# A change to a kernel

A Trainium2 kernel in raw Bass. Each change is traced through the code before it is run; then its result is given, and at the end why.

## The inputs

The reference program's inputs, by name, type and shape:

~~~text
x: float32 [6250, 128]
src: int32 [100000]
dst: int32 [100000]
L0_gnn_W: float32 [128, 128]
L0_gnn_att_src: float32 [8, 16]
L0_gnn_att_dst: float32 [8, 16]
L0_gnn_bias: float32 [128]
L0_gnn_bn_gamma: float32 [128]
L0_gnn_bn_beta: float32 [128]
L1_gnn_W: float32 [128, 128]
L1_gnn_b: float32 [128]
L1_gnn_gamma: float32 [128]
L1_gnn_beta: float32 [128]
L2_gnn_W_pre: float32 [256, 128]
L2_gnn_b_pre: float32 [128]
L2_gnn_W_post: float32 [1664, 128]
L2_gnn_b_post: float32 [128]
L2_gnn_W_lin: float32 [128, 128]
L2_gnn_b_lin: float32 [128]
L2_gnn_gamma: float32 [128]
L2_gnn_beta: float32 [128]
L3_gnn_W_l: float32 [128, 128]
L3_gnn_b_l: float32 [128]
L3_gnn_W_r: float32 [128, 128]
L3_gnn_b_r: float32 [128]
L3_gnn_att: float32 [128]
L3_gnn_bias: float32 [128]
~~~

## The kernel

This version passes the check below. Parts that the changes do not touch are left out, as marked.

~~~python
import concourse.bass as bass
from concourse import mybir
from contextlib import ExitStack
import math
F32, I32, BF16 = mybir.dt.float32, mybir.dt.int32, mybir.dt.bfloat16
ALU, ACT, AX = mybir.AluOpType, mybir.ActivationFunctionType, mybir.AxisListType
P = 128
D = 128
N = 6250
E = 100000
TILES = -(-N // P)
LAST = N - (TILES - 1) * P
# ... lines 13 to 17 left out
STEPS = GROUPS * GROUP
IT = -(-(STEPS + GROUP) // P)
SPAD = IT * P
SLOTS = GROUP * P
BIG = 1e38
HEADS, HF = 8, 16
LN_EPS = BN_EPS = STD_EPS = 1e-5
SOFTMAX_EPS = 1e-16
SLOPE = 0.2
AVG_LOG = math.log(17.0)
SRC_ROWS = 125
SRC_COLS = E // SRC_ROWS
PICKS = -(-CHUNKS // GROUP)
PICKED = PICKS * GROUP
RING = 16
COUNTED = GROUP
COUNTS = SRC_COLS // COUNTED
CH = 4
NCH = -(-TILES // CH)
PNA_PARTS = 13
# ... lines 38 to 43 stand in the diff
        g[name] = ctx.enter_context(nc.sbuf_tensor(name, shape, dt))
    g["gathered"] = [ctx.enter_context(nc.semaphore(f"gathered{b}")) for b in range(4)]
    g["rows_gathered"] = [16 * IT, 0, 0, 0]
    g["picked"] = [ctx.enter_context(nc.semaphore(f"picked{r}")) for r in range(4)]
    sb("eye", [P, P], F32)
    sb("iota_row", [P, P], F32)
    sb("iota_col", [P, 1], F32)
    sb("ones", [P, P], F32)
    sb("mhalf", [P, P], F32)
    sb("loc", [P, SPAD], F32)
    sb("src_idx", [P, SPAD], I32)
    sb("chunk_src", [P, PICKED], I32)
    sb("rows", [65, SPAD], I32)
    g["tile_row"], g["slot_row"] = g["rows"][0:1, :], g["rows"][32:33, :]
    g["batch_row"] = g["rows"][64:65, 0:GROUPS]
    sb("rs_out", [P, TILES], F32)
    sb("cnt", [P, TILES], F32)
    sb("X", [P, TILES, D], F32)
    sb("end_idx", [P, TILES], I32)
    sb("norms", [P, 6], F32)
# ... lines 64 to 67 left out
    sb("W2", [D, 2 * D], F32)
# ... lines 69 to 71 left out
    sb("W3", [D, 2 * D + 1], F32)
    sb("b3", [P, 2 * D + 1], F32)
# ... lines 74 to 92 left out
def wait(eng, sem, value):
    if isinstance(value, int) and value <= 0:
        return
    eng.wait_ge(sem, value)
# ... lines 97 to 141 left out
def build_steps(nc, g, x, src, dst, w, H0, XPA, lo_f, hi_f):
    with ExitStack() as ctx:
        def sb(name, shape, dt):
            return ctx.enter_context(nc.sbuf_tensor(name, shape, dt))
        sem = Semaphores(nc, g, "")
        CN = 3
# ... lines 148 to 161 left out
        before = sb("before", [P, IT, SPAD], BF16)
# ... lines 163 to 192 left out
        HT = sb("HT", [P, 2, CN * P], F32)
# ... lines 194 to 209 left out
        weight_loads = [
# ... lines 211 to 213 left out
            (g["W2"][:, 0:D], w["L2_gnn_W_pre"][D:2 * D, :]), (g["W2"][:, D:2 * D], w["L2_gnn_W_pre"][0:D, :]),
            (g["b_pre"][:], w["L2_gnn_b_pre"].partition_broadcast(P)),
            (g["W3"][:, 0:D], w["L3_gnn_W_l"]), (g["W3"][:, D + 1:2 * D + 1], w["L3_gnn_W_r"]),
            (g["b3"][:, 0:D], w["L3_gnn_b_l"].partition_broadcast(P)),
            (g["b3"][:, D + 1:2 * D + 1], w["L3_gnn_b_r"].partition_broadcast(P)),
# ... lines 219 to 264 left out
        def piece(c):
            return slice(c * XCN * CN, (c + 1) * XCN * CN)
        def own_tiles(j):
            return slice(j * CN, min((j + 1) * CN, TILES))
        def own_width(j):
            return min((j + 1) * CN, TILES) - j * CN
        def root_tiles(i):
            return slice(i * RT, min((i + 1) * RT, TILES))
        with nc.Block() as block:
            @block.gpsimd
            def _(pool):
# ... lines 276 to 290 left out
                def root(i):
                    rows = rstd[:, root_tiles(i)]
                    pool.wait_ge(n_var, i + 1)
                    pool.tensor_scalar(rows, row_mv[:, root_tiles(i), 1], 1.0, LN_EPS, ALU.mult, ALU.add).then_inc(n_scaled, 1)
                    pool.wait_ge(n_scaled, i + 1)
                    pool.tensor_tensor(rows, rows, g["mhalf"][:, 0:rows.shape[1]], ALU.pow).then_inc(n_root, 1)
# ... lines 297 to 363 left out
            def _(act):
# ... lines 365 to 373 left out
                def columns_of(j):
                    act.wait_ge(n_turned, j + 1)
                    wait(act, n_product, j - 1)
                    cols = slice(0, own_width(j) * P)
                    nc.scalar.copy(HT[:, j % 2, cols], ps_t[:, j % 2, cols]).then_inc(n_ht, 1)
                def products_of(j):
                    act.wait_ge(n_product, j + 1)
                    nc.scalar.copy(XPA[:, own_tiles(j), :], (ps_p, ps_o)[j % 2][:, 0:own_width(j) * NC0].rearrange("p (u n) -> p u n", n=NC0)).then_inc(n_xpa, 1)
                act.wait_ge(w_turned, 1)
                nc.scalar.copy(WT[:], ps_t[:, 0, 0:P]).then_inc(wt_in, 1)
                act.wait_ge(w_product, 1)
                nc.scalar.copy(g["W0"][:, D:NC0], ps_t[:, 2, 0:2 * HEADS]).then_inc(w_done, 1)
                for j in range(NCN + 2):
# ... lines 387 to 390 left out
                    if j >= 2:
                        products_of(j - 2)
# ... lines 393 to 395 left out
            def _(dve):
# ... lines 397 to 461 left out
                then(V.tensor_tensor(tile_c[:], iota_p[:], chunk_f[:], ALU.subtract))
                then(V.tensor_scalar(tile_c[:], tile_c[:], float(TILES - 1), float(P), ALU.min, ALU.mult))
                for h in range(2):
                    cols = slice(h * HALF, (h + 1) * HALF)
                    ins = V.tensor_tensor(tile_f[:, cols], iota_s[0:1, cols], ps_c[0:1, h, 0:HALF], ALU.subtract)
# ... lines 467 to 487 left out
                V.tensor_tensor(locp[:], ef[:, :, P:2 * P], V_tile, ALU.subtract).then_inc(turned, 1)
# ... lines 489 to 503 left out
                def cols(k):
                    return slice(k * P, (k + 1) * P)
                for k in range(IT):
                    dve.wait_ge(edges_turned, k + 1)
                    wide = slice(k * P, min((k + 1) * P, PICKED))
# ... lines 509 to 533 left out
            def _(pe):
# ... lines 535 to 551 left out
                def project(j):
                    pe.wait_ge(n_ht, j + 1)
                    wait(pe, n_xpa, j - 1)
                    for u in range(own_width(j)):
                        ins = nc.tensor.matmul((ps_p, ps_o)[j % 2][:, u * NC0:(u + 1) * NC0], HT[:, j % 2, u * P:(u + 1) * P],
# ... lines 557 to 591 left out
def per_feature(v, tiles=TILES):
    return v.unsqueeze(1).to_broadcast([P, tiles, v.shape[1]])
class ResidualNorm:
    def __init__(self, nc, g, ctx, name, norm, ch, products, rows_ring, residual=True):
        self.nc, self.g, self.ch, self.residual = nc, g, ch, residual
        self.n = -(-TILES // ch)
        self.R = rows_ring
        def sb(n, shape, dt=F32):
            return ctx.enter_context(nc.sbuf_tensor(name + n, shape, dt))
# ... lines 601 to 612 left out
        self.H = sb("H", [P, rows_ring, ch, D])
        self.TB = ctx.enter_context(nc.psum_tensor(name + "TB", [P, 2, 512], F32))
        self.TP = None
        if products:
            self.HT = sb("HT", [P, 2, ch, P])
# ... lines 618 to 621 left out
        self.col_mean = sem("col_mean")
        self.col_var = sem("col_var")
        self.col_root = sem("col_root")
        self.col_step = sem("col_step")
        self.col_ready = sem("col_ready")
        self.applied = sem("applied")
        self.tb_done = sem("tb_done")
        self.x_in = sem("x_in")
        self.row_stats = sem("row_stats")
        self.row_var = sem("row_var")
        self.scaled = sem("scaled")
        self.root = sem("root")
        self.nmr_done = sem("nmr_done")
        self.h_done = sem("h_done")
        self.xh_done = sem("xh_done")
        self.turned = sem("turned")
        self.ht_in = sem("ht_in")
        self.product = sem("product")
        self.taken = sem("taken")
    def tiles(self, j):
# ... lines 642 to 647 stand in the diff
        act.wait_ge(self.ut_turned, j + 1)
        self.nc.scalar.activation(self.UT[:, self.cols(j)], self.TB[:, j % 2, 0:self.width(j) * P], ACT.Identity,
                                  bias=bias).then_inc(self.ut_in, 1)
    def column_stats(self, dve, j):
        lo = j * self.ch * P
        dve.wait_ge(self.ut_in, j + 1)
        self.nc.vector.bn_stats(self.cs[:, j, :], self.UT[:, lo:min(N, lo + self.ch * P)]).then_inc(self.col_stats, 1)
    def column_scale(self, dve):
        V = self.nc.vector
        dve.wait_ge(self.col_stats, self.n)
        V.bn_aggr(self.cmv[:], self.cs[:].rearrange("p k s -> p (k s)")).then_inc(self.col_mean, 1)
        dve.wait_ge(self.col_root, 1)
        V.tensor_tensor(self.scl[:], self.ccol[:], self.gamma, ALU.mult).then_inc(self.col_step, 1)
        dve.wait_ge(self.col_step, 1)
        V.scalar_tensor_tensor(self.shf[:], self.cmv[:, 0:1], -1.0, self.scl[:], ALU.mult, ALU.mult).then_inc(self.col_step, 1)
        dve.wait_ge(self.col_step, 2)
        V.tensor_tensor(self.shf[:], self.shf[:], self.beta, ALU.add).then_inc(self.col_ready, 1)
    def column_root(self, pool):
        pool.wait_ge(self.col_mean, 1)
        pool.tensor_scalar(self.ccol[:], self.cmv[:, 1:2], 1.0, BN_EPS, ALU.mult, ALU.add).then_inc(self.col_var, 1)
# ... lines 668 to 673 left out
    def back(self, pe, j, rows=None):
        pe.wait_ge(self.applied, j + 1)
        wait(pe, self.x_in, j - 1)
        for u in range(self.width(j)):
            t = j * self.ch + u
            out, column = self.TB[:, j % 2, u * P:(u + 1) * P], self.UT[:, t * P:(t + 1) * P]
            if rows is None:
                ins = self.nc.tensor.transpose(out, column, self.g["eye"][:])
            else:
                self.nc.tensor.matmul(out, column, self.g["eye"][:], start=True, stop=False)
                ins = self.nc.tensor.matmul(out, self.g["eye"][:], rows[:, t, :], start=False, stop=True)
# ... lines 685 to 689 left out
    def statistics(self, dve, j):
        V = self.nc.vector
        t0 = j * self.ch
# ... lines 693 to 710 left out
    def normalise(self, act, j):
        act.wait_ge(self.nmr_done, j + 1)
        if self.residual:
            wait(act, self.xh_done, j - self.R + 1)
        wait(act, self.turned if self.TP is not None else self.taken, j - self.R + 1)
        for u in range(self.width(j)):
            t = j * self.ch + u
            ins = self.nc.scalar.activation(self.H[:, j % self.R, u, :], self.g["X"][:, t, :], ACT.Relu,
                                            bias=self.nmr[:, t:t + 1], scale=self.rstd[:, t:t + 1])
        ins.then_inc(self.h_done, 1)
    def add_rows(self, pool, j):
        X = self.g["X"][:, self.tiles(j), :]
        pool.wait_ge(self.h_done, j + 1)
        pool.tensor_tensor(X, X, self.H[:, j % self.R, 0:self.width(j), :], ALU.add).then_inc(self.xh_done, 1)
    def turn(self, pe, j):
        pe.wait_ge(self.h_done, j + 1)
        wait(pe, self.ht_in, j - 1)
        for u in range(self.width(j)):
            ins = self.nc.tensor.transpose(self.TP[:, j % 2, u * P:(u + 1) * P], self.H[:, j % self.R, u, :], self.g["eye"][:])
        ins.then_inc(self.turned, 1)
# ... lines 731 to 737 stand in the diff
    def __init__(self, eng, sem, before):
        self.eng, self.sem, self.n = eng, sem, before
    def then(self, ins):
        ins.then_inc(self.sem, 1)
        self.n = self.n + 1
        self.eng.wait_ge(self.sem, self.n)
def gather_step(g, pool, table, out, step, gathered):
    pool.indirect_dma_start(out=out, out_offset=None, in_=table,
                            in_offset=bass.IndirectOffsetOnAxis(ap=g["src_idx"][:, step:step + 1], axis=0)).then_inc(gathered, 16)
def onehot_rows(nodes, loc, k):
    return (nodes[:].unsqueeze(1).to_broadcast([P, GROUP, P]),
            loc[:, bass.ds(k * GROUP, GROUP)].unsqueeze(2).to_broadcast([P, GROUP, P]))
def gat_pass(nc, g, table, XPA, ACC, lo_f, hi_f):
    heads, hd, AC = HEADS, HF, ACC.shape[2]
    own_slope, destination = XPA[:, :, D:D + heads], XPA[:, :, D + heads:D + 2 * heads]
    WC = D + heads
    ROWS = GROUP * heads
    CHANGES = GROUP + 2
    with ExitStack() as ctx:
        def sb(n, shape, dt=F32):
            return ctx.enter_context(nc.sbuf_tensor("e_" + n, shape, dt))
        def ps(n, shape):
            return ctx.enter_context(nc.psum_tensor("e_" + n, shape, F32))
# ... lines 761 to 765 left out
        S = sb("S", [P, 2, GROUP, P])
# ... lines 767 to 802 left out
        before, beyond = ET[0:ROWS, 192:193], ET[0:ROWS, 200:201]
# ... lines 804 to 856 left out
        with nc.Block() as block:
# ... lines 858 to 901 left out
            def _(act):
# ... lines 903 to 910 left out
                def squares(k, b, steps):
                    if steps[0] == 0:
                        nc.scalar.copy(LOC[:, b, :], g["loc"][:, bass.ds(k * GROUP, GROUP)]).then_inc(loc_in, 1)
# ... lines 914 to 921 left out
                def weights(k, b):
# ... lines 923 to 925 left out
                    nc.scalar.copy(weight, RH[:, b % 2, :, D:WC]).then_inc(p_done, 1)
                def whole_steps(k, b):
                    wait_alone(act, beyond_done, k - 1, stood)
                    nc.scalar.copy(passed[:, b % 2].rearrange("o d (h s) -> o d h s", h=heads),
# ... lines 930 to 953 left out
            def _(dve):
# ... lines 955 to 961 left out
                c.then(V.tensor_tensor(exact, destination, split[:, :, 0, :], ALU.subtract))
                c.then(V.tensor_copy(split[:, :, 1, :], exact))
                c.then(V.tensor_tensor(exact, exact, split[:, :, 1, :], ALU.subtract))
# ... lines 965 to 970 left out
                for h in range(2):
                    cols = slice(h * STEPS // 2, (h + 1) * STEPS // 2)
# ... lines 973 to 1009 left out
                def maxima(k, b):
# ... lines 1011 to 1017 left out
                    V.scalar_tensor_tensor(drop[:], MF[:, p, 0:1], before, CM[:, 0:1],
                                           ALU.add, ALU.subtract).then_inc(drop_done, 1)
                def differences(k, b):
                    p = b % 2
                    dve.wait_ge(stab_done, k + 1)
                    V.tensor_tensor(DIF[:], SC[:, p], stab, ALU.subtract).then_inc(dif_done, 1)
                    V.tensor_tensor(RH[:, p, :, WC:AC], stab.rearrange("p h s -> p s h"),
                                    has[:, bass.ds(k * GROUP, GROUP)].unsqueeze(2).to_broadcast([P, GROUP, heads]), ALU.mult)
                def weighted_rows(k, b, parts):
                    if parts[0] == 0:
                        dve.wait_ge(p_done, k + 1)
                    for part in parts:
                        steps = slice(part * GROUP // 4, (part + 1) * GROUP // 4)
# ... lines 1031 to 1039 left out
                def rescale(k, tiles):
                    dve.wait_ge(r_done, k + 1)
                    dve.wait_ge(acc_done, CHANGES * k + 1)
                    for cols in (slice(0, D), slice(D, WC)):
                        rows = ACC[:, bass.ds(tiles[0], 1), cols].rearrange("p o (h f) -> p (o h) f", h=heads)
                        V.tensor_tensor(rows, rows, R[:].unsqueeze(2).to_broadcast([P, heads, rows.shape[2]]),
# ... lines 1046 to 1172 left out
def gatv2_pass(nc, g, table, minus_xr, ACC, att):
    AC = D + 1
    HALF = GROUP // 2
    with ExitStack() as ctx:
        def sb(n, shape, dt=F32):
            return ctx.enter_context(nc.sbuf_tensor("v_" + n, shape, dt))
        sem = Semaphores(nc, g, "v_")
        G = sb("G", [P, 4, GROUP, AC + 1])
        XR = sb("XR", [P, TILES, 3, D], BF16)
# ... lines 1182 to 1189 left out
        S = sb("S", [P, 2, GROUP, P])
# ... lines 1191 to 1213 left out
        last_row, before = ROWS[0:1, 160:160 + GROUP], ROWS[0:GROUP, 192:193]
# ... lines 1215 to 1255 left out
        def half(h):
            return slice(h * HALF * P, (h + 1) * HALF * P)
        with nc.Block() as block:
# ... lines 1259 to 1302 left out
            def _(act):
                for j in range(PARTS + 1):
                    if j < PARTS:
                        tiles = slice(j * per, (j + 1) * per)
                        nc.scalar.copy(XR[:, tiles, 0, :], minus_xr[:, tiles, :]).then_inc(high_split, 1)
                    if j >= 1:
                        tiles = slice((j - 1) * per, j * per)
                        act.wait_ge(acc_done, j)
                        nc.scalar.copy(XR[:, tiles, 1, :], minus_xr[:, tiles, :]).then_inc(middle_split, 1)
# ... lines 1312 to 1320 left out
                def destinations(k, h):
                    wait_alone(act, nx_done, 2 * k + h + 1, stood)
                    wait_alone(act, lz_done, 2 * (k - 1) + h + 1, stood)
                    nc.scalar.copy(NXS[:, half(h)], NX[:]).then_inc(nxs_done, 1)
# ... lines 1325 to 1329 left out
                def weighted_rows(k, b):
                    wait_alone(act, r_done, k, stood)
                    wait_alone(act, weights_done, k + 1, stood)
                    nc.scalar.copy(PW[:], NX[:, 0:2 * GROUP]).then_inc(pw_done, 1)
# ... lines 1334 to 1353 left out
            def _(dve):
# ... lines 1355 to 1359 left out
                for j in range(PARTS + 1):
                    if j < PARTS:
                        tiles = slice(j * per, (j + 1) * per)
                        dve.wait_ge(high_split, j + 1)
                        V.tensor_tensor(minus_xr[:, tiles, :], minus_xr[:, tiles, :], XR[:, tiles, 0, :], ALU.subtract).then_inc(acc_done, 1)
                    if j >= 1:
                        tiles = slice((j - 1) * per, j * per)
                        dve.wait_ge(middle_split, j)
                        ins = V.tensor_tensor(XR[:, tiles, 2, :], minus_xr[:, tiles, :], XR[:, tiles, 1, :], ALU.subtract)
# ... lines 1369 to 1376 left out
                def larger(k, h):
# ... lines 1378 to 1380 left out
                    V.tensor_tensor(LZ[:, half(h)], GT[:, half(h)], NXS[:, half(h)], ALU.max).then_inc(lz_done, 1)
# ... lines 1382 to 1403 left out
                def maxima(k, b):
# ... lines 1405 to 1409 left out
                    V.scalar_tensor_tensor(drop[:], MF[:, c, 0:1], before, CM[:, 0:1], ALU.add, ALU.subtract).then_inc(drop_done, 1)
                    V.tensor_tensor(DIF[:], scores, CM[:], ALU.subtract).then_inc(dif_done, 1)
# ... lines 1412 to 1459 left out
            def _(pe):
                def tiles_of(k):
                    return load_tiles(nc, mybir.EngineType.PE, g["tile_row"], k * GROUP, GROUP)
                def destinations(k, b, tiles, h):
# ... lines 1464 to 1467 left out
                    for s in range(HALF):
                        step = h * HALF + s
                        for part in range(3):
                            ins = nc.tensor.matmul(NX[:, s * P:(s + 1) * P],
                                                   XR[:, bass.ds(tiles[step], 1), part, :].rearrange("p o d -> p (o d)"),
# ... lines 1473 to 1552 left out
def sum_pass(nc, g, table, ACC, w):
# ... lines 1554 to 1557 left out
    with ExitStack() as ctx:
        sem = Semaphores(nc, g, name)
        G = ctx.enter_context(nc.sbuf_tensor(name + "G", [P, RING * GROUP, AC], F32))
        S = ctx.enter_context(nc.sbuf_tensor(name + "S", [P, 2, GROUP, P], F32))
# ... lines 1562 to 1584 left out
        with nc.Block() as block:
# ... lines 1586 to 1594 left out
            def _(act):
# ... lines 1596 to 1598 left out
                for q in range(BATCHES):
# ... lines 1600 to 1602 left out
                    nc.scalar.copy(WT[:, 0:turned, :], FUSED[:, 0:turned * P].rearrange("p (u n) -> p u n", n=P)).then_inc(wt_in, 1)
                    act.wait_ge(w_product, q + 1)
                    if q == BATCHES - 1:
                        nc.scalar.activation(g["W3"][:, D:D + 1], FUSED[:, 4 * P - 3:4 * P - 2], ACT.Copy, scale=SLOPE)
                        nc.scalar.activation(g["b3"][:, D:D + 1], FUSED[:, 4 * P - 2:4 * P - 1], ACT.Copy, scale=SLOPE)
                        nc.scalar.activation(g["b_fused"][:], FUSED[:, 4 * P - 1:4 * P], ACT.Identity, bias=b_lin[:])
                    nc.scalar.copy(g["WF"][:, batch(q).start:batch(q).stop, :], FUSED[:, 0:width * D].rearrange("p (u d) -> p u d", d=D)).then_inc(w_done, 1)
# ... lines 1610 to 1640 left out
            def _(pe):
                pe.wait_ge(weights_in, 16 * 4)
                for q in range(BATCHES):
# ... lines 1644 to 1646 left out
                    if q == BATCHES - 1:
                        ins = nc.tensor.transpose(FUSED[:, len(batch(q)) * P:(len(batch(q)) + 1) * P], g["W3"][:, 0:D], g["eye"][:])
# ... lines 1649 to 1670 left out
class PnaFinish:
    def __init__(self, nc, g, ctx, XR):
        self.nc, self.g = nc, g
        flat = XR[:].rearrange("p t d -> p (t d)")
# ... lines 1675 to 1683 left out
    def ends_of_tile(self, pool, j, u, t, rows=(STEPS + 1) * P):
        pool.indirect_dma_start(out=self.LH[:, j % PNA_RING, u].rearrange("p m d -> p (m d)"), out_offset=None, in_=self.g["ends2"][0:rows, :],
                                in_offset=bass.IndirectOffsetOnAxis(ap=self.g["end_idx"][:, t:t + 1], axis=0)).then_inc(self.lh_in[j % PNA_RING], 16)
    def own_rows(self, sp, j):
        tiles = slice(j * PNA_CP, min((j + 1) * PNA_CP, TILES))
# ... lines 1689 to 1693 left out
        V = self.nc.vector
# ... lines 1695 to 1700 left out
def moments_pass(nc, g, table, extremes, ACC, fin):
    name = "m_"
    Q = 4
    PAIRS = GROUP // 2
    with ExitStack() as ctx:
        def sb(n, shape, dt=F32):
            return ctx.enter_context(nc.sbuf_tensor(name + n, shape, dt))
# ... lines 1708 to 1710 left out
        S = sb("S", [P, 2, GROUP, P])
# ... lines 1712 to 1743 left out
        stored = [[sem(f"stored{c}{q}") for q in range(PAIRS)] for c in range(2)]
# ... lines 1745 to 1758 left out
        with nc.Block() as block:
            @block.gpsimd
            def _(pool):
# ... lines 1762 to 1780 left out
                for c in range(2):
                    for q in range(PAIRS):
                        pool.wait_ge(stored[c][q], 16 * (GROUPS // 2 - 2))
# ... lines 1784 to 1786 left out
            def _(sp):
                clear_retired(g, sp)
                rows = extremes.rearrange("(s p) c -> p s c", p=P)
                def masks(k, b):
                    sp.dma_start(MS[:, b, :], g["row_start"][bass.ds(k * SLOTS, SLOTS)].partition_broadcast(P)).then_inc(masks_in[b], 16)
                def body(k, i, b):
# ... lines 1793 to 1795 left out
                    for q in range(PAIRS):
                        sp.wait_ge(xb_done, PAIRS * k + q + 1)
                        sp.dma_start(rows[:, bass.ds(k * GROUP + 2 * q + 1, 2), :], XB[:, b % 2, q]).then_inc(stored[b % 2][q], 16)
# ... lines 1799 to 1801 left out
                sp.dma_start(rows[:, 0, :], zero[:]).then_inc(zero_stored, 16)
# ... lines 1803 to 1806 left out
                for c in range(2):
                    for q in range(PAIRS):
                        sp.wait_ge(stored[c][q], 16 * (GROUPS // 2))
            @block.scalar
            def _(act):
# ... lines 1812 to 1819 left out
                def back(k, i, b):
                    for q in range(PAIRS):
                        wait_alone(act, bk_done, PAIRS * k + q + 1, stood)
                        if not (isinstance(k, int) and k < 2):
                            wait_alone(act, stored[b % 2][q], 16 * (2 * i + b // 2), stood)
                        nc.scalar.copy(XB[:, b % 2, q], BK[:, q % 2, :].rearrange("p (s c) -> p s c", s=2)).then_inc(xb_done, 1)
                def onehots(k, b):
                    nc.scalar.copy(LOC[:, b % 2, :], g["loc"][:, bass.ds(k * GROUP, GROUP)]).then_inc(loc_in, 1)
# ... lines 1828 to 1850 left out
            def _(dve):
# ... lines 1852 to 1865 left out
                def rows_of_ends():
# ... lines 1867 to 1881 left out
                    c.then(V.tensor_tensor(upto_tile[:], upto_tile[:], sums_f[:, 1, :], ALU.subtract))
# ... lines 1883 to 1908 left out
            def _(pe):
# ... lines 1910 to 1951 left out
                for m, rows in enumerate((not_later, all_ones)):
                    ins = nc.tensor.matmul(UPTO[:, m].rearrange("p c t -> p (c t)"), rows[:], digits[:].rearrange("p c t -> p (c t)"),
# ... lines 1954 to 1961 left out
def gat_to_gcn(nc, g, ACC, XPA, H0):
    with ExitStack() as ctx:
        def sb(n, shape):
            return ctx.enter_context(nc.sbuf_tensor("f0_" + n, shape, F32))
        st = ResidualNorm(nc, g, ctx, "r0_", 0, CH, False, 4)
        sem = st.sem
        T = sb("T", [P, TILES, D])
# ... lines 1969 to 1977 left out
        stored = sem("stored")
        with nc.Block() as block:
# ... lines 1980 to 1989 left out
            def _(sp):
                clear_retired(g, sp)
                rows = g["tab1"].rearrange("(t p) d -> p t d", p=P)
                for j in range(st.n):
                    sp.wait_ge(st.taken, j + 1)
                    sp.dma_start(rows[:, st.tiles(j), :], T[:, st.tiles(j), :]).then_inc(stored, 16)
                sp.wait_ge(stored, 16 * st.n)
# ... lines 1997 to 2009 left out
            def _(pe):
                for j in range(st.n):
                    wait(pe, st.ut_in, j - 1)
                    pe.wait_ge(own_scaled, j + 1)
                    for u in range(st.width(j)):
                        t = j * CH + u
# ... lines 2016 to 2022 left out
            def _(dve):
# ... lines 2024 to 2031 left out
                c.then(V.tensor_tensor(r[:], r[:], mx[:], ALU.subtract))
                c.then(V.tensor_tensor(es, es, mx[:], ALU.subtract))
# ... lines 2034 to 2039 left out
                def by_head(rows, weight, j, done):
                    heads = rows[:, st.tiles(j), 0:D].rearrange("p t (h f) -> p t h f", h=HEADS)
# ... lines 2042 to 2051 left out
                for j in range(st.n + 3):
                    if j < st.n:
                        st.add(dve, j)
                        st.statistics(dve, j)
                    if 0 <= j - 1 < st.n:
                        st.shift(dve, j - 1)
                    i = j - 3
                    if i >= 0:
                        dve.wait_ge(st.h_done, i + 1)
                        V.tensor_tensor(T[:, st.tiles(i), :], st.H[:, i % st.R, 0:st.width(i), :],
                                        g["rs_out"][:, st.tiles(i)].unsqueeze(2).to_broadcast([P, st.width(i), D]),
                                        ALU.mult).then_inc(st.taken, 1)
        sem.retire()
def gcn_to_pna(nc, g, ACC):
    with ExitStack() as ctx:
        def sb(n, shape, dt=F32):
            return ctx.enter_context(nc.sbuf_tensor("f1_" + n, shape, dt))
        st = ResidualNorm(nc, g, ctx, "r1_", 1, CH, True, 4)
        sem = st.sem
        AT = sb("AT", [P, 2, CH * P])
        HTF = sb("HTF", [P, TILES, P])
        B = sb("B", [P, TILES, D])
# ... lines 2074 to 2079 stand in the diff
        a_turned = sem("a_turned")
        at_in = sem("at_in")
        b_in = sem("b_in")
        stored = sem("stored")
        with nc.Block() as block:
            @block.gpsimd
            def _(pool):
                pool.wait_ge(counted, 2)
                for j in range(st.n):
                    rs = rs_in[:, st.tiles(j)]
                    pool.tensor_tensor(rs, rs, g["mhalf"][:, 0:st.width(j)], ALU.pow).then_inc(rs_root, 1)
                st.column_root(pool)
                for j in range(st.n + 2):
                    if j < st.n:
                        st.row_root(pool, j)
                    if j >= 2:
                        st.add_rows(pool, j - 2)
            @block.sync
            def _(sp):
                clear_retired(g, sp)
                tab2, own = (g[n].rearrange("(t p) d -> p t d", p=P) for n in ("tab2", "own2"))
                for j in range(st.n):
                    tl = st.tiles(j)
                    sp.wait_ge(st.ht_in, j + 1)
                    sp.dma_start(g["ht2"][:, st.cols(j)], HTF[:, tl, :].rearrange("p t n -> p (t n)")).then_inc(stored, 16)
                    sp.wait_ge(b_in, j + 1)
                    sp.dma_start(tab2[:, tl, :], B[:, tl, :]).then_inc(stored, 16)
                    sp.wait_ge(st.taken, j + 1)
                    sp.dma_start(own[:, tl, :], PD[:, tl, :]).then_inc(stored, 16)
                sp.wait_ge(stored, 16 * 3 * st.n)
            @block.scalar
            def _(act):
                for j in range(st.n + 1):
                    if j < st.n:
                        act.wait_ge(a_turned, j + 1)
                        wait(act, st.ut_turned, j - 1)
                        nc.scalar.copy(AT[:, j % 2, 0:st.width(j) * P], st.TP[:, j % 2, 0:st.width(j) * P]).then_inc(at_in, 1)
                    if j >= 1:
                        st.columns_in(act, j - 1, g["b1"][:])
                for j in range(st.n + 4):
                    if j < st.n:
                        st.apply(act, j)
                    if 0 <= j - 2 < st.n:
                        st.normalise(act, j - 2)
                    if 0 <= j - 3 < st.n:
                        st.turned_in(act, j - 3, HTF[:, st.tiles(j - 3), :])
# ... lines 2126 to 2132 stand in the diff
                    if j < st.n:
                        pe.wait_ge(rows_scaled, j + 1)
                        wait(pe, at_in, j - 1)
                        for u in range(st.width(j)):
                            ins = nc.tensor.transpose(st.TP[:, j % 2, u * P:(u + 1) * P], ACC[:, j * CH + u, 0:D], g["eye"][:])
                        ins.then_inc(a_turned, 1)
                    i = j - 1
                    if i >= 0:
                        pe.wait_ge(at_in, i + 1)
                        wait(pe, st.ut_in, i - 1)
                        nc.tensor.matmul(st.TB[:, i % 2, 0:st.width(i) * P], g["W1"][:], AT[:, i % 2, 0:st.width(i) * P],
                                         start=True, stop=True).then_inc(st.ut_turned, 1)
                for j in range(st.n + 3):
                    if j < st.n:
                        st.back(pe, j)
                    if 0 <= j - 2 < st.n:
                        st.turn(pe, j - 2)
                    i = j - 3
                    if i >= 0:
# ... lines 2152 to 2161 stand in the diff
                V = nc.vector
                V.tensor_copy(g["cnt"][:], ACC[:, :, D]).then_inc(counted, 1)
                V.tensor_scalar(rs_in[:], ACC[:, :, D], 1.0, None, ALU.max).then_inc(counted, 1)
                for j in range(st.n + 3):
                    if j < st.n:
                        rows = ACC[:, st.tiles(j), 0:D]
                        dve.wait_ge(rs_root, j + 1)
                        V.tensor_tensor(rows, rows, rs_in[:, st.tiles(j)].unsqueeze(2).to_broadcast([P, st.width(j), D]),
                                        ALU.mult).then_inc(rows_scaled, 1)
                    if j >= 3:
                        st.column_stats(dve, j - 3)
                st.column_scale(dve)
                for j in range(st.n + 4):
                    if j < st.n:
                        st.add(dve, j)
                        st.statistics(dve, j)
                    if 0 <= j - 1 < st.n:
# ... lines 2179 to 2186 stand in the diff
    CP = PNA_CP
    RING = PNA_RING
    PARTS = 13
    URING = 3
    with ExitStack() as ctx:
        def sb(n, shape, dt=F32):
            return ctx.enter_context(nc.sbuf_tensor("f2_" + n, shape, dt))
        st = ResidualNorm(nc, g, ctx, "r2_", 2, CP, True, 3, residual=False)
        sem = st.sem
        mean, sq, T = ACC[:, :, 0:D], ACC[:, :, D:2 * D], ACC[:, :, 0:D + 1]
        OWN, LH = fin.OWN, fin.LH
        HR = sb("HR", [P, RING, CP * P])
        M2 = sb("M2", [P, 2, CP, D])
        HP = sb("HP", [P, 2, 4, P])
        T0 = sb("T0", [P, 2, D])
        U = sb("U", [P, URING, D])
        s1, s2, has, rd = fin.s1, fin.s2, fin.has, fin.rd
        OP = ctx.enter_context(nc.psum_tensor("f2_OP", [P, 4, 512], F32))
        own_in, lh_in = fin.own_in, fin.lh_in
        hr_in = [sem(f"hr_in{b}") for b in range(RING)]
        meaned = sem("meaned")
        scaled = sem("scaled2")
        owned = sem("owned")
        squared = sem("squared")
        varied = sem("varied")
        clipped = sem("clipped")
        rooted = sem("rooted")
        lh_added = sem("lh_added")
        added = sem("added")
        p_turned = sem("p_turned")
        hp_in = sem("hp_in")
        p_product = sem("p_product")
        t0_in = sem("t0_in")
        second = sem("second")
        u_done = sem("u_done")
# ... lines 2222 to 2227 stand in the diff
                for j in range(PNA_AHEAD, st.n):
                    wait(pool, p_turned, upto[j - RING] if j >= RING else 0)
                    for u in range(st.width(j)):
                        fin.ends_of_tile(pool, j, u, j * CP + u)
                st.column_root(pool)
                for j in range(st.n):
                    st.row_root(pool, j)
            @block.sync
            def _(sp):
                clear_retired(g, sp)
                for j in range(st.n):
                    w = st.width(j)
                    if j >= RING:
                        sp.wait_ge(added, j - RING + 1)
                        sp.wait_ge(lh_added, j - RING + 1)
                        sp.wait_ge(p_product, upto[j - RING])
                        fin.own_rows(sp, j)
# ... lines 2245 to 2252 stand in the diff
                def square(j):
                    act.wait_ge(meaned, j + 1)
                    wait(act, varied, j - 1)
                    nc.scalar.activation(M2[:, j % 2, 0:st.width(j), :], mean[:, st.tiles(j), :], ACT.Square).then_inc(squared, 1)
                def root(j):
                    act.wait_ge(clipped, j + 1)
                    nc.scalar.activation(sq[:, st.tiles(j), :], sq[:, st.tiles(j), :], ACT.Sqrt).then_inc(rooted, 1)
                def parts_in(t):
                    act.wait_ge(p_turned, t + 1)
                    wait(act, p_product, t - 1)
                    nc.scalar.copy(HP[:, t % 2], st.TP[:, t % 2, :].rearrange("p (a n) -> p a n", a=4)).then_inc(hp_in, 1)
                def first_term(t):
                    act.wait_ge(p_product, t + 1)
                    wait(act, u_done, t - 1)
                    nc.scalar.copy(T0[:, t % 2], OP[:, t % 2, 0:D]).then_inc(t0_in, 1)
                def columns_in(j):
                    act.wait_ge(u_turned, upto[j])
                    nc.scalar.activation(st.UT[:, st.cols(j)], st.TB[:, j % 2, 0:st.width(j) * P], ACT.Identity,
                                         bias=g["b_fused"][:]).then_inc(st.ut_in, 1)
                for j in range(2):
                    square(j)
                    root(j)
                for t in range(TILES):
                    j = t // CP
# ... lines 2277 to 2279 left out
                    if t % CP == 0 and j + 2 < st.n:
                        square(j + 2)
                    if t % CP == 1 and j >= 2:
                        columns_in(j - 2)
                    if t % CP == 2 and j + 2 < st.n:
                        root(j + 2)
                first_term(TILES - 1)
                for j in range((TILES - 2) // CP - 1, st.n):
# ... lines 2288 to 2296 left out
            def _(pe):
                def turn(t):
                    j, u = t // CP, t % CP
# ... lines 2300 to 2307 left out
                def multiply(t):
                    j, u = t // CP, t % CP
# ... lines 2310 to 2313 left out
                    for a in range(4):
                        nc.tensor.matmul(OP[:, t % 2, 0:3 * D].rearrange("p (r d) -> p r d", r=3), HP[:, t % 2, a, :],
                                         g["WF"][:, 1 + a:PARTS:4, :], start=(a == 0), stop=False)
                    nc.tensor.matmul(OP[:, t % 2, 0:D], HR[:, j % RING, u * P:(u + 1) * P], g["WF"][:, 0, :],
                                     start=False, stop=True).then_inc(p_product, 1)
                def turn_out(t):
                    j, u = t // CP, t % CP
                    pe.wait_ge(u_done, t + 1)
                    if u == 0:
                        wait(pe, st.ut_in, j - 1)
                    nc.tensor.transpose(st.TB[:, j % 2, u * P:(u + 1) * P], U[:, t % URING], g["eye"][:]).then_inc(u_turned, 1)
                for t in range(TILES + 3):
                    if t < TILES:
                        turn(t)
                    if 0 <= t - 1 < TILES:
                        multiply(t - 1)
                    if t >= 3:
                        turn_out(t - 3)
                for j in range(st.n + 3):
                    if j < st.n:
                        st.back(pe, j)
                    if 0 <= j - 2 < st.n:
                        st.turn(pe, j - 2)
# ... lines 2337 to 2349 stand in the diff
                def by_tile(v, j):
                    return v[:, st.tiles(j)].unsqueeze(2).to_broadcast([P, st.width(j), D])
                def moments(j):
                    tl, w = st.tiles(j), st.width(j)
                    V.tensor_tensor(mean[:, tl, :], mean[:, tl, :], by_tile(rd, j), ALU.mult).then_inc(meaned, 1)
                    V.tensor_tensor(sq[:, tl, :], sq[:, tl, :], by_tile(rd, j), ALU.mult).then_inc(scaled, 1)
                    own = OWN[:, j % RING, 0:w, :]
                    dve.wait_ge(own_in[j % RING], 16 * (j // RING + 1))
                    V.tensor_tensor(own, own, by_tile(has, j), ALU.mult).then_inc(owned, 1)
                def deviations(j):
                    tl, w = st.tiles(j), st.width(j)
                    dve.wait_ge(squared, j + 1)
                    dve.wait_ge(scaled, j + 1)
                    V.tensor_tensor(sq[:, tl, :], sq[:, tl, :], M2[:, j % 2, 0:w, :], ALU.subtract).then_inc(varied, 1)
                    dve.wait_ge(owned, j + 1)
                    V.tensor_tensor(mean[:, tl, :], mean[:, tl, :], OWN[:, j % RING, 0:w, :], ALU.add).then_inc(added, 1)
                    dve.wait_ge(varied, j + 1)
                    V.tensor_scalar(sq[:, tl, :], sq[:, tl, :], 0.0, STD_EPS, ALU.max, ALU.add).then_inc(clipped, 1)
                def ends_of_runs(j):
                    w = st.width(j)
# ... lines 2370 to 2373 left out
                def other_terms(t):
                    dve.wait_ge(t0_in, t + 1)
                    V.scalar_tensor_tensor(T0[:, t % 2], OP[:, t % 2, D:2 * D], s1[:, t:t + 1], T0[:, t % 2], ALU.mult, ALU.add).then_inc(second, 1)
                    wait(dve, u_turned, t - URING + 1)
                    dve.wait_ge(second, t + 1)
                    V.scalar_tensor_tensor(U[:, t % URING], OP[:, t % 2, 2 * D:3 * D], s2[:, t:t + 1], T0[:, t % 2],
# ... lines 2380 to 2383 left out
                    ends_of_runs(j)
                for t in range(TILES):
                    j = t // CP
                    if t % CP == 0 and j + 2 < st.n:
                        moments(j + 2)
                    if t >= 1:
                        other_terms(t - 1)
                    if t % CP == 1 and j + 2 < st.n:
                        deviations(j + 2)
                        ends_of_runs(j + 2)
                    if t % CP == 2 and j >= 2:
                        st.column_stats(dve, j - 2)
                other_terms(TILES - 1)
                for j in range((TILES - 3) // CP - 1, st.n):
                    st.column_stats(dve, j)
                st.column_scale(dve)
                for j in range(st.n + 4):
                    if j < st.n:
                        st.add(dve, j)
                        st.statistics(dve, j)
# ... lines 2404 to 2416 stand in the diff
        g["loc_end"] = ctx.enter_context(nc.sbuf_tensor("loc_end", [P, SPAD], F32))
        H0 = ctx.enter_context(nc.sbuf_tensor("H0", [P, TILES, D], F32))
        XPA = ctx.enter_context(nc.sbuf_tensor("XPA", [P, TILES, D + 2 * HEADS], F32))
        lo_f = ctx.enter_context(nc.sbuf_tensor("lo_f", [SRC_ROWS, SRC_COLS], BF16))
        hi_f = ctx.enter_context(nc.sbuf_tensor("hi_f", [SRC_ROWS, SRC_COLS], BF16))
        build_steps(nc, g, w["x"], w["src"], w["dst"], w, H0, XPA, lo_f, hi_f)
        ACC = ctx.enter_context(nc.sbuf_tensor("ACC0", [P, TILES, D + 2 * HEADS], F32))
        gat_pass(nc, g, g["tab0"], XPA, ACC, lo_f, hi_f)
        gat_to_gcn(nc, g, ACC, XPA, H0)
def layer_gcn(nc, g, w):
    with ExitStack() as ctx:
        ACC = ctx.enter_context(nc.sbuf_tensor("ACC1", [P, TILES, D + 1], F32))
        sum_pass(nc, g, g["tab1"], ACC, w)
        gcn_to_pna(nc, g, ACC)
def layer_pna(nc, g, XR):
    with ExitStack() as ctx:
        ACC = ctx.enter_context(nc.sbuf_tensor("ACC2", [P, TILES, 2 * D], F32))
        fin = PnaFinish(nc, g, ctx, XR)
        moments_pass(nc, g, g["tab2"], g["ends2"], ACC, fin)
        pna_to_gatv2(nc, g, ACC, XR, fin)
def layer_gatv2(nc, g, XR, out):
    with ExitStack() as ctx:
        sem = Semaphores(nc, g, "z_")
        ACC = ctx.enter_context(nc.sbuf_tensor("ACC3", [P, TILES, D + 1], F32))
        gatv2_pass(nc, g, g["tab3"], XR, ACC, g["att"][:])
# ... lines 2442 to 2446 left out
        stored = sem("stored")
        with nc.Block() as block:
            @block.vector
            def _(dve):
# ... lines 2451 to 2455 left out
                for j in range(NCH):
                    tl = slice(j * CH, min((j + 1) * CH, TILES))
# ... lines 2458 to 2461 left out
                    else:
                        dve.wait_ge(scaled, j)
                        V.tensor_tensor(ACC[:, tl, 1:D + 1], ACC[:, tl, 1:D + 1], per_feature(g["bias3"][:], tl.stop - tl.start), ALU.add).then_inc(divided, 1)
# ... lines 2465 to 2467 left out
            def _(act):
                act.wait_ge(denominators, 2)
                for j in range(1, NCH):
                    for t in range(j * CH, min((j + 1) * CH, TILES)):
# ... lines 2472 to 2474 left out
            def _(sp):
                whole = (TILES - 1) * P
                rows = out[0:whole, :].rearrange("(t p) d -> p t d", p=P)
                for j in range(NCH - 1):
                    sp.wait_ge(out_rows, j + 1)
                    sp.dma_start(rows[:, j * CH:(j + 1) * CH, :], g["X"][:, j * CH:(j + 1) * CH, :]).then_inc(stored, 16)
                sp.wait_ge(out_rows, NCH)
                sp.dma_start(out[whole:N, :], g["X"][0:LAST, TILES - 1, :]).then_inc(stored, 16)
                sp.wait_ge(stored, 16 * NCH)
def gnn_kernel(nc, w, out):
    with ExitStack() as ctx:
# ... lines 2486 to 2488 left out
        with nc.sbuf_tensor("XR3n", [P, TILES, D], F32) as XR:
            layer_pna(nc, g, XR)
            layer_gatv2(nc, g, XR, out)
# ... lines 2492 to 2509 left out
~~~

## The check

Each version is built for the chip and then run in the instruction-level simulator with its race detector on. The run must end, and the outputs must be finite and agree with the reference within bounds. A version can fail by a data race, a semaphore race, a deadlock, NaN or inf, wrong values, a read of memory that it has not written, or a refusal by the build. The simulator fills memory that was never written with NaN and refuses most reads of bytes that still belong to an earlier tile.

## Change 1, to the kernel above

~~~diff
--- before.py
+++ after.py
@@ -38,6 +38,7 @@
 PNA_CP = 3
 PNA_RING = 5
 PNA_AHEAD = 2
+PAIR = 2
 def whole_program_tensors(nc, ctx):
     g = {"retired": None}
     def sb(name, shape, dt):
@@ -642,6 +643,10 @@
         return slice(j * self.ch, min((j + 1) * self.ch, TILES))
     def width(self, j):
         return min((j + 1) * self.ch, TILES) - j * self.ch
+    def products_of(self, j):
+        return -(-min((j + 1) * self.ch, TILES) // PAIR) if j >= 0 else 0
+    def whole_pairs(self, j):
+        return self.products_of(j) if j >= self.n - 1 else max(0, (j + 1) * self.ch // PAIR)
     def cols(self, j):
         return slice(j * self.ch * P, min((j + 1) * self.ch, TILES) * P)
     def columns_in(self, act, j, bias):
@@ -731,7 +736,7 @@
     def turned_in(self, act, j, out=None):
         act.wait_ge(self.turned, j + 1)
         if out is None:
-            wait(act, self.product, j - 1)
+            wait(act, self.product, self.products_of(j - 2))
             out = self.HT[:, j % 2, 0:self.width(j), :]
         self.nc.scalar.copy(out, self.TP[:, j % 2, 0:self.width(j) * P].rearrange("p (u n) -> p u n", n=P)).then_inc(self.ht_in, 1)
 class Count:
@@ -2074,6 +2079,8 @@
         PD = sb("PD", [P, TILES, D])
         rs_in = sb("rs_in", [P, TILES])
         OP = ctx.enter_context(nc.psum_tensor("f1_OP", [P, 2, 2, 512], F32))
+        def product_rows(i, half):
+            return OP[:, i % 2].rearrange("p b (v m d) -> p (b v) m d", v=2, m=2)[:, 0:st.width(i), half, :]
         counted = sem("counted")
         rs_root = sem("rs_root")
         rows_scaled = sem("rows_scaled")
@@ -2126,7 +2133,7 @@
                     i = j - 4
                     if i >= 0:
                         act.wait_ge(st.product, i + 1)
-                        nc.scalar.copy(B[:, st.tiles(i), :], OP[:, i % 2, 0, 0:st.width(i) * D].rearrange("p (u d) -> p u d", d=D)).then_inc(b_in, 1)
+                        nc.scalar.copy(B[:, st.tiles(i), :], product_rows(i, 0)).then_inc(b_in, 1)
             @block.tensor
             def _(pe):
                 for j in range(st.n + 1):
@@ -2152,10 +2159,9 @@
                         pe.wait_ge(st.ht_in, i + 1)
                         wait(pe, b_in, i - 1)
                         wait(pe, st.taken, i - 1)
-                        for half in range(2):
-                            for u in range(st.width(i)):
-                                ins = nc.tensor.matmul(OP[:, i % 2, half, u * D:(u + 1) * D], HTF[:, i * CH + u, :],
-                                                       g["W2"][:, half * D:(half + 1) * D], start=True, stop=True)
+                        for u in range(st.width(i)):
+                            ins = nc.tensor.matmul(OP[:, i % 2, u // 2, (u % 2) * 2 * D:(u % 2 + 1) * 2 * D], HTF[:, i * CH + u, :],
+                                                   g["W2"][:], start=True, stop=True)
                         ins.then_inc(st.product, 1)
             @block.vector
             def _(dve):
@@ -2179,8 +2185,8 @@
                         st.shift(dve, j - 1)
                     i = j - 4
                     if i >= 0:
-                        dve.wait_ge(st.product, i + 1)
-                        V.tensor_tensor(PD[:, st.tiles(i), :], OP[:, i % 2, 1, 0:st.width(i) * D].rearrange("p (u d) -> p u d", d=D),
+                        dve.wait_ge(b_in, i + 1)
+                        V.tensor_tensor(PD[:, st.tiles(i), :], product_rows(i, 1),
                                         per_feature(g["b_pre"][:], st.width(i)), ALU.add).then_inc(st.taken, 1)
         sem.retire()
 def pna_to_gatv2(nc, g, ACC, XR, fin):
@@ -2222,6 +2228,11 @@
         u_turned = sem("u_turned")
         stored = sem("stored")
         upto = [min((j + 1) * CP, TILES) for j in range(st.n)]
+        W = 2 * D + 1
+        def pairs_of(j):
+            return range(st.whole_pairs(j - 1), st.whole_pairs(j)) if 0 <= j < st.n else range(0)
+        def pair_tiles(p):
+            return slice(p * PAIR, min((p + 1) * PAIR, TILES))
         with nc.Block() as block:
             @block.gpsimd
             def _(pool):
@@ -2245,8 +2256,9 @@
                     sp.dma_start(HR[:, j % RING, 0:w * P], g["ht2"][:, st.cols(j)]).then_inc(hr_in[j % RING], 16)
                 rows = g["tab3"].rearrange("(t p) d -> p t d", p=P)
                 for j in range(st.n):
-                    sp.wait_ge(st.taken, j + 1)
-                    sp.dma_start(rows[:, st.tiles(j), :], T[:, st.tiles(j), :]).then_inc(stored, 16)
+                    tiles = slice(pair_tiles(pairs_of(j).start).start, pair_tiles(pairs_of(j).stop - 1).stop)
+                    sp.wait_ge(st.taken, pairs_of(j).stop)
+                    sp.dma_start(rows[:, tiles, :], T[:, tiles, :]).then_inc(stored, 16)
                 sp.wait_ge(stored, 16 * st.n)
             @block.scalar
             def _(act):
@@ -2337,13 +2349,12 @@
                     i = j - 3
                     if i >= 0:
                         pe.wait_ge(st.ht_in, i + 1)
-                        wait(pe, st.taken, i - 1)
-                        for u in range(st.width(i)):
-                            nc.tensor.matmul(OP[:, 2 * (i % 2), u * (D + 1):(u + 1) * (D + 1)], st.HT[:, i % 2, u, :],
-                                             g["W3"][:, 0:D + 1], start=True, stop=True)
-                            ins = nc.tensor.matmul(OP[:, 2 * (i % 2) + 1, u * D:(u + 1) * D], st.HT[:, i % 2, u, :],
-                                                   g["W3"][:, D + 1:2 * D + 1], start=True, stop=True)
-                        ins.then_inc(st.product, 1)
+                        for p in pairs_of(i):
+                            wait(pe, st.taken, p - 1)
+                            tiles = pair_tiles(p)
+                            for t in range(tiles.start, tiles.stop):
+                                ins = nc.tensor.matmul(OP[:, t % 4, 0:W], st.HT[:, t // CP % 2, t % CP, :], g["W3"][:], start=True, stop=True)
+                            ins.then_inc(st.product, 1)
             @block.vector
             def _(dve):
                 V = nc.vector
@@ -2404,13 +2415,14 @@
                     if 0 <= j - 1 < st.n:
                         st.shift(dve, j - 1)
                     i = j - 4
-                    if i >= 0:
-                        w = st.width(i)
-                        dve.wait_ge(st.product, i + 1)
-                        V.tensor_tensor(T[:, st.tiles(i), :], OP[:, 2 * (i % 2), 0:w * (D + 1)].rearrange("p (u d) -> p u d", d=D + 1),
-                                        per_feature(g["b3"][:, 0:D + 1], w), ALU.add)
-                        V.scalar_tensor_tensor(XR[:, st.tiles(i), :], OP[:, 2 * (i % 2) + 1, 0:w * D].rearrange("p (u d) -> p u d", d=D), -1.0,
-                                               per_feature(g["b3"][:, D + 1:2 * D + 1], w), ALU.mult, ALU.subtract).then_inc(st.taken, 1)
+                    for p in pairs_of(i):
+                        tiles = pair_tiles(p)
+                        w = tiles.stop - tiles.start
+                        rows = OP[:, tiles.start % 4:tiles.start % 4 + w, 0:W]
+                        dve.wait_ge(st.product, p + 1)
+                        V.tensor_tensor(T[:, tiles, :], rows[:, :, 0:D + 1], per_feature(g["b3"][:, 0:D + 1], w), ALU.add)
+                        V.scalar_tensor_tensor(XR[:, tiles, :], rows[:, :, D + 1:W], -1.0,
+                                               per_feature(g["b3"][:, D + 1:W], w), ALU.mult, ALU.subtract).then_inc(st.taken, 1)
         sem.retire()
 def layer_gat(nc, g, w):
     with ExitStack() as ctx:
~~~

### Trace

1. The hunks, in order.
- `PAIR = 2`: a new constant.
- `ResidualNorm.products_of` and `whole_pairs`: index helpers.
- `turned_in`: the wait on `product` before the copy into `HT[:, j % 2]` becomes `products_of(j - 2)`.
- `gcn_to_pna`: `product_rows`, a view of `f1_OP` [P, 2, 2, 512].
- ACT copy into `B`: reads that view, half 0.
- PE: one matmul of 256 columns per tile instead of two of 128.
- DVE: waits on `b_in` instead of `product`, reads half 1.
- `pna_to_gatv2`: `W = 257`, `pairs_of`, `pair_tiles`.
- SP: stores of `T` by pair ranges, waits on `taken` counted in pairs.
- PE: matmul of 257 columns into `OP[:, t % 4]`, `product` once per pair.
- DVE: reads `rows`, writes `T` and `XR`, `taken` once per pair.

2. Layout in `f1_OP`. For tile u the matmul writes bank `u // 2`, columns `(u % 2) * 256` to +256. The view splits 512 into v=2, m=2, d=128 and merges b with v. The strides are b 512 and v 256, so the merge is uniform and index u lands at 256u. That is bank u//2, column 256·(u%2), with `half` at +128. `W2[:, 0:D]` feeds m=0 and `W2[:, D:2D]` feeds m=1, which `B` and `PD` took before. For i=12 the width is 1 and the view has one row, in bank 0. Each output is 1 KiB inside one 2 KiB bank. Closed.

3. Does the second `start=True` in a bank harm the first tile's result? The Trainium skill's PSUM page says first_mm clears the written bits over the bank and not the data. Each matmul is a complete group with `start=True, stop=True`, on disjoint columns, so nothing accumulates afterwards. Closed.

4. Bank conflict between ACT and DVE. Previously half 0 and half 1 lay in different banks; now both engines read the same banks. The PSUM page counts read against read as a collision. Is the pair ordered? ACT: `act.wait_ge(st.product, i + 1)`, copy, `.then_inc(b_in, 1)`. DVE: `dve.wait_ge(b_in, i + 1)`. The increment sits on the copy itself, so the DVE read of group i starts after ACT's read of group i. ACT at i+1 reads parity (i+1)%2, two other banks. ACT at i+2 needs product i+3, and PE before writing i+2 does `wait(pe, st.taken, i - 1)` with i+2 in place of i, which is taken ≥ i+1, DVE's read of i. Closed by that wait. The PE write is also ordered behind ACT by `wait(pe, b_in, i - 1)`. DVE sees PE's data through ACT's wait.

5. Can DVE waiting for ACT close a cycle? At trip j DVE wants b_in j-3, from ACT trip j. ACT trip j needs `apply(j)`, `normalise(j-2)` with `nmr_done` j-1 (the shift of j-2, DVE trip j-1), `turned_in(j-3)` with turned j-2 (PE trip j-1), then product j-3 (PE trip j-1). PE trip j-1 needs, for i=j-4, taken j-5, that is DVE group j-6 at trip j-2. Its `back(j-1)` needs x_in j-2, DVE `add(j-3)`. Nothing there needs a later DVE instruction. The bodies of `apply`, `add` and `shift` are left out and unchanged. At the last trip j=16, i=12 the same holds. Closed.

6. Pair arithmetic. TILES=49, CP=3, `st.n`=17. `whole_pairs`: j=-1 gives 0, j=0 gives 1, j=1 gives 3, j=2 gives 4, j=3 gives 6, j=14 gives 22, j=15 gives 24, j=16 gives `products_of(16)`=25. So `pairs_of` is {0}, {1,2}, {3}, {4,5}, ..., {22,23}, {24}. None is empty, and pair 24 is tile 48 alone. A negative i in DVE gives range(0). PE runs to j=19 (i=16), DVE to j=20 (i=16): 25 products, 25 takes.

7. Is HT present when PE reads it? For i, `pe.wait_ge(st.ht_in, i + 1)` covers tiles below 3(i+1). The pairs of i end at or below that: i=1 ends at tile 5, i=2 at tile 7, i=15 at tile 47, i=16 at tile 48. Tile 2 is read at i=1 from slot 0, so chunk 0 must survive longer than before.

8. HT reuse. `turned_in(2)` overwrites slot 0 and waits for `products_of(0)`=2, so pair 1 (tiles 2,3) is done. `turned_in(3)` waits `products_of(1)`=3, pairs 0 to 2, tiles to 5. `turned_in(16)` waits `products_of(14)`=ceil(45/2)=23, so pair 22 with tile 44 is done. `turned_in(0)` and `(1)` have a negative argument, giving 0, which `wait` skips. `product` is incremented on the last matmul of the pair, and the TensorE page gives matmuls completing in program order. Closed by `self.products_of(j - 2)`. In `gcn_to_pna` `out` is given, so the branch is unused.

9. Banks of `f2_OP`. Pair p uses banks 0,1 for even p, 2,3 for odd p; `tiles.start % 4` is 0 or 2, so the slice never passes 4. PE before pair p: `wait(pe, st.taken, p - 1)`, so pair p-2 is taken. DVE may then read only pair p-1, in the other two banks. `taken` is on the second DVE read; VectorE is a strict FIFO, and the PSUM reads of the first precede it. The output is 257·4 = 1028 bytes, inside a bank and under 512 columns. Phase one's readers of banks 0 and 1, `first_term(48)` on ACT and `other_terms(48)` on DVE, precede `turned_in(0)` in ACT order and `column_scale` in DVE order. PE sees both through `ht_in` and `applied`. Closed.

10. Deadlock with the tighter `taken` wait. PE trip 4 (i=1, p=2) needs taken 1, DVE's pair 0 at DVE trip 4. PE trip 6 (i=3, p=5) needs pair 3 from i=2, DVE trip 6. In general PE trip j needs DVE trip j. DVE trip j needs tb from `back(j)`, issued earlier in PE trip j, then statistics, the pool's root, and products of i=j-4 from PE trip j-1. ACT `turned_in(j-3)` needs `products_of(j-5)`, whose last pair belongs to i ≤ j-4, PE trip j-1. ACT's phase-two loop is left out; with each step in its usual order no wait points forward. Last: pair 24 needs taken 23, pair 22, i=15, DVE trip 19, while PE is at trip 19. DVE trip 19 needs pairs 22 and 23 from PE trip 18. Closed.

11. Operands. `rows[:, :, 0:129]` is [P, w, 129] against `per_feature(b3[:, 0:129], w)`; `rows[:, :, 129:257]` is [P, w, 128] against `b3[:, 129:257]`. One PSUM input each. The advanced-details page allows one instruction to read several banks. W3's column 128 is the fused one, written in `sum_pass`, and columns 129 on are W_r, so values keep their meaning.

12. SP stores. j=0: tiles 0:2 after taken 1; j=1: tiles 2:6 after taken 3; j=15: 44:48 after 24; j=16: 48:49 after 25. Ranges abut, each waits for its own last pair, and 17 increments of 16 match `16 * st.n`. Closed.

13. `XR` shares bytes with `fin` buffers. Its first write still follows `product` 1, hence all of phase one, as every reader of those buffers in the printed lines is in phase one. No tensor grows.

14. Weighing. No fault was found. The riskiest new access is ACT and DVE both reading the same `f1_OP` banks, closed by `dve.wait_ge(b_in, i + 1)`; next is chunk j-2 held in HT across a straddling pair, closed by `products_of(j - 2)`. The residual doubt is the left-out ACT loop. The forecast is a pass.

Verdict before the run: it passes the check (chance of passing: 93 in 100).

### Result

The version passed the check. It also gave the right result on a Trainium2 chip.

## Why change 1 passed

A near version failed with a data race:

~~~text
RaceCondition: Single-core race (core 0)
WRITE(r2_HT) without proper synchronization with prior op READ(r2_HT) which is PE instruction #9431, but this WRITE is only synchronized with PE instructions through #9427.
Prior Instruction I-80508 :  PE Matmult out=[dt.float32@f2_OP_set+1536:[[2048, 128], [1, 257]]] in=[dt.float32@W3_set:[[257, 128], [1, 257]], dt.float32@r2_HT_set+384:[[768, 128], [1, 128]]] start_tensor_calc=True stop_tensor_calc=True tile_size=(128, 128) tile_position=(0, 0)  update:S[r2_product]++1
[cut]
~~~

From that version to this one:

~~~diff
--- before.py
+++ after.py
@@ -646,4 +646,6 @@
     def products_of(self, j):
         return -(-min((j + 1) * self.ch, TILES) // PAIR) if j >= 0 else 0
+    def whole_pairs(self, j):
+        return self.products_of(j) if j >= self.n - 1 else max(0, (j + 1) * self.ch // PAIR)
     def cols(self, j):
         return slice(j * self.ch * P, min((j + 1) * self.ch, TILES) * P)
@@ -2229,5 +2231,5 @@
         W = 2 * D + 1
         def pairs_of(j):
-            return range(st.products_of(j - 1), st.products_of(j)) if 0 <= j < st.n else range(0)
+            return range(st.whole_pairs(j - 1), st.whole_pairs(j)) if 0 <= j < st.n else range(0)
         def pair_tiles(p):
             return slice(p * PAIR, min((p + 1) * PAIR, TILES))
~~~

The easiest place to break was a pair that straddles two chunks. HT holds chunks of three tiles, and pairs hold two. Pair 1 is tiles 2 and 3, and tile 3 belongs to chunk 1. `pe.wait_ge(st.ht_in, i + 1)` vouches only for tiles below 3(i+1). The line that keeps it right is `max(0, (j + 1) * self.ch // PAIR)` in `whole_pairs`: it rounds down, so pair 1 waits for i=1.

The near version used `products_of`, which rounds up: `pairs_of(0)` was pairs 0 and 1, so PE at i=0 multiplied tiles 0 to 3. The message's `r2_HT_set+384` is slot 1, u=0, and `f2_OP_set+1536` is bank 3, so t%6=3 and t%4=3: likely tile 3, the first of tiles 3, 15, 27 and 39. In those trips four matmuls follow the transposes, which fits a write synchronised through #9427 and a read at #9431. For tile 3, `turned_in(1)` waits for `turned` 2 and, with `products_of(-1)` = 0, for no product. So nothing orders its write against that read.

The rule comes from the code and the message: a read must follow the wait that covers its chunk. The other direction, reuse of a slot, is held by `wait(act, self.product, self.products_of(j - 2))`, which rightly rounds up.

The trace in hindsight. The forecast was right. Step 7 decided it: the pairs of i end within 3(i+1) tiles, exactly what the near version broke. Step 8 closed the reuse of a slot. 

Step 5 rested partly on left-out method bodies, step 10 on a left-out ACT loop, and step 13 on the left-out aliasing of `XR`. The passing run settles these doubts for the simulator, and the run on a chip gave the right result. Step 14 ranked the shared `f1_OP` banks as riskiest; that risk is real and closed by `dve.wait_ge(b_in, i + 1)`, while the near version failed in `r2_HT`.

To carry over. When work is regrouped so that a group straddles two buffered chunks, check both roundings: which groups may start after a chunk's arrival wait (round down), and how many must finish before the slot is overwritten (round up).
